# A change to a kernel

A Trainium2 kernel in raw Bass. Each change is traced through the code before it is run; then its result is given, and at the end why.

## The inputs

From the reference program:

~~~python
kernel_name = 'mk_lm_tower_d1_tok_ids512_r4_6e5a39'
~~~

The reference program's inputs, by name, type and shape:

~~~text
x: int32 [2, 1024]
mask_BS_i1_0: int32 [2, 1024]
itok_BS_0_999: int32 [2, 1024]
itok_BS_0_63: int32 [2, 1024]
mask_BS_i0_1: int32 [2, 1024]
mask_BS_b0_1: bool [2, 1024]
L0_tok_emb: float32 [128, 192]
L0_tok_Wq: float32 [2, 192, 192]
L0_tok_bq: float32 [2, 192]
L0_tok_Wk: float32 [2, 192, 192]
L0_tok_bk: float32 [2, 192]
L0_tok_Wv: float32 [2, 192, 192]
L0_tok_bv: float32 [2, 192]
L0_tok_Wo: float32 [2, 192, 192]
L0_tok_bo: float32 [2, 192]
L0_tok_W1: float32 [2, 768, 192]
L0_tok_b1: float32 [2, 768]
L0_tok_W2: float32 [2, 192, 768]
L0_tok_b2: float32 [2, 192]
L0_tok_g1: float32 [2, 192]
L0_tok_beta1: float32 [2, 192]
L0_tok_g2: float32 [2, 192]
L0_tok_beta2: float32 [2, 192]
L0_tok_gf: float32 [192]
L0_tok_betaf: float32 [192]
L0_tok_Wc: float32 [128, 192]
L0_tok_bc: float32 [128]
L0_attn_decay_logit: float32 [128]
L0_attn_W_out: float32 [128, 128]
L0_attn_b_out: float32 [128]
L0_attn_conv_w: float32 [128, 1, 5]
L0_attn_conv_b: float32 [128]
L0_attn_ln1_g: float32 [128]
L0_attn_ln1_b: float32 [128]
L0_attn_ln2_g: float32 [128]
L0_attn_ln2_b: float32 [128]
L0_attn_W1: float32 [256, 128]
L0_attn_b1: float32 [256]
L0_attn_W2: float32 [128, 256]
L0_attn_b2: float32 [128]
L0_ffn_Wg: float32 [128, 8]
L0_ffn_bg: float32 [8]
L0_ffn_W1: float32 [8, 128, 512]
L0_ffn_b1: float32 [8, 512]
L0_ffn_W2: float32 [8, 512, 128]
L0_ffn_b2: float32 [8, 128]
~~~

## The kernel

This version passes the check below. Parts that the changes do not touch are left out, as marked.

~~~python
from contextlib import ExitStack
import numpy as np
import concourse.bass as bass
from concourse import mybir
ALU = mybir.AluOpType
ACT = mybir.ActivationFunctionType
AX = mybir.AxisListType
F32 = mybir.dt.float32
BF16 = mybir.dt.bfloat16
F16 = mybir.dt.float16
I32 = mybir.dt.int32
U8 = mybir.dt.uint8
P = 128
B, T = 2, 1024
NB = T // P
CH = 512
NC = T // CH
BPC = CH // P
L, D, H, FF = 2, 192, 12, 768
DH = D // H
DLO, DHI = P, D - P
DM = 128
HID = 256
KC = 5
E, EH = 8, 512
EPS = 1e-5
# ... lines 27 to 40 left out
NT = (B * T + E * (P - 1)) // P
REGION = B * T + P
# ... lines 43 to 56 stand in the diff
ROW = U - LEAD
# ... lines 58 to 64 stand in the diff
        work_sems = []
        def sem(name, work=True):
            s = ctx.enter_context(nc.semaphore(name))
            if work:
                work_sems.append(s)
            return s
        ps = [ctx.enter_context(nc.psum_tensor(f"bank{i}", [P, CH], F32)) for i in range(8)]
# ... lines 72 to 92 left out
        idf = sb("idf", [P, P], F32)
# ... lines 94 to 96 left out
        colc = sb("colc", [P, 4], F32)
        bm = sb("bm", [P, D], F32)
        ones = sb("ones", [P, P], F32)
        onesb = sb("onesb", [P, P], BF16)
        epst = sb("epst", [P, 1], F32)
# ... lines 102 to 106 left out
        q0s = sb("q0s", [P, H, H], BF16)
# ... lines 108 to 128 left out
        cmv = sb("cmv", [P, 2, NB, 2], F32)
        cve = sb("cve", [P, 2, NB], F32)
        crs = sb("crs", [P, 2, NB], F32)
# ... lines 132 to 135 left out
        wos = sb("wos", [P, DM], F32)
        bo2s = sb("bo2s", [2, DM], F32)
        l12 = sb("l12", [P, 4], F32)
        aw1s = sb("aw1s", [P, HID], F32)
        ab1s = sb("ab1s", [P, 2], F32)
# ... lines 141 to 161 stand in the diff
                return layers.enter_context(nc.sbuf_tensor(name, shape, dt))
            stack = lsb("stack", [P, 2 * H, T], BF16)
# ... lines 164 to 167 left out
            hid = lsb("hid", [P, FF // P, CH], F32)
        h0 = sb("h0", [P, T], F32)
# ... lines 170 to 175 stand in the diff
            x1 = rsb("x1", T)
            st = rsb("st", T)
            d1 = rsb("d1", T)
# ... lines 179 to 198 stand in the diff
        pfull = hid[0:H, 0:4, :].rearrange("p (i a) b -> p i (a b)", i=2)
        padw = (ata[0:1, :], atb[0:1, :])
        arrive = sem("arrive", False)
        go = sem("go", False)
        spare = sem("spare", False)
# ... lines 204 to 214 stand in the diff
        e_relu = sem("e_relu", False)
        ey_mm = sem("ey_mm", False)
        o_ready = sem("o_ready", False)
        dest_ready = sem("dest_ready", False)
        o_out = [sem(f"o_out{i}", False) for i in range(OBUF)]
# ... lines 220 to 227 left out
        dve_own = sem("dve_own")
# ... lines 229 to 280 left out
        z_ready = sem("z_ready")
        z_mm = sem("z_mm")
        ln_out = sem("ln_out")
# ... lines 284 to 289 left out
        c_rstd = sem("c_rstd")
# ... lines 291 to 293 left out
        lg_mm = sem("lg_mm")
        lg_sub = sem("lg_sub")
# ... lines 296 to 301 stand in the diff
        assert last - first + 1 == len(work_sems)
        ROUNDS = 1 + L + 1
        class Link:
            def __init__(self, eng, own):
                self.eng, self.own, self.count = eng, own, 0
            def link(self, ins):
                self.count += 1
                ins.then_inc(self.own, 1)
                self.eng.wait_ge(self.own, self.count)
# ... lines 311 to 316 left out
        class Stages:
            def __init__(self, eng):
                self.eng, self.count = eng, 0
            def meet(self):
                self.arrive()
                self.pass_()
# ... lines 323 to 325 left out
            def pass_(self):
                self.eng.wait_ge(stage, 4 * self.count)
# ... lines 328 to 338 left out
        def blk(n, k=1):
            return slice(n * P, (n + k) * P)
        def nat_bank(v):
            return ps[v % 4] if v < LEAD else ps[v % 2]
        def half(b):
            return slice(b * HH, (b + 1) * HH)
        consts = [
            (idf[:, :], ident), (bandf[:, :, :], band), (colc[:, :], cols), (embs[:, :], emb),
            (lfa[:, :], lnf[0:DLO, :]), (lfb[0:DHI, :], lnf[DLO:D, :]),
# ... lines 348 to 354 stand in the diff
        @block.sync
        def _(sp):
            def load_qkv(l):
                w = wqkv[bass.ds(l, 1), :, :].rearrange("o k n -> (o k) n")
# ... lines 359 to 377 left out
            with sp.Fori(0, B) as b:
                sp.dma_start(idsi, x[bass.ds(b, 1), :].to_broadcast([P, T])).then_inc(ids_in, 16)
                sp.dma_start(padu[:, :], pad[bass.ds(b, 1), :]).then_inc(pad_in, 16)
# ... lines 381 to 384 left out
                with sp.Fori(0, L) as l:
                    sp.dma_start(stack[R_BIAS:R_MAX, 0:H, :].rearrange("p h t -> p (h t)"), qrows).then_inc(rows_in, 16)
                    sp.dma_start(stack[R_MAX:K_ALL, H:2 * H, :].rearrange("p h t -> p (h t)"), krows).then_inc(rows_in, 16)
# ... lines 388 to 397 left out
                    load_qkv(1 - l)
# ... lines 399 to 435 stand in the diff
                                            pattern=[[1, D]], channel_multiplier=-DH))
            ch.link(nc.gpsimd.affine_select(out=bm[:, :], in_=bm[:, :], compare_op=ALU.is_ge, fill=0.0, base=DH - 1,
# ... lines 438 to 447 left out
            def rstd_of_half(j, w, c):
# ... lines 449 to 451 left out
                nc.gpsimd.tensor_tensor(crs[:, w, cb], cve[:, w, cb], colc[:, 3:4].to_broadcast([P, BPC]),
                                        ALU.pow).then_inc(c_rstd, 1)
            with pool.Fori(0, B) as b:
                end_round(pool, b * ROUNDS, True)
                with pool.Fori(0, L) as l:
# ... lines 457 to 459 left out
                    for s in range(U + 18):
                        u = s - 1
                        if 0 <= u < U and u % SHARE != SHARE - 1:
# ... lines 463 to 466 left out
                            nc.gpsimd.tensor_tensor(p2[:, u % RING, 0:w], p32[:, u % RING, 0:w], p1[:, u % RING, 0:w],
                                                    ALU.subtract).then_inc(p2_pool, 1)
                        n, r = divmod(s, H)
                        for g, at in ((0, 4), (1, 10)):
                            if r == at and n < NB:
# ... lines 472 to 478 left out
                                nc.gpsimd.tensor_tensor(
                                    pvt[:, g, 0, :, :], v0b[:, half(g), :],
                                    eg[:, n % 4, half(g)].unsqueeze(2).to_broadcast([P, HH, DH]),
                                    ALU.mult).then_inc(pvg_ready, 1)
# ... lines 483 to 492 left out
                for j in range(2 * NC):
                    rstd_of_half(j, *divmod(j, NC))
                sg.meet()
                for j in range(NB, 2 * NB):
                    rstd_of(j)
# ... lines 498 to 510 stand in the diff
                pool.wait_ge(dest_ready, i + 1)
                pool.wait_ge(o_ready, i + 1)
                nc.gpsimd.indirect_dma_start(
                    out=flat, out_offset=bass.IndirectOffsetOnAxis(ap=dest[:, i:i + 1], axis=0),
                    in_=ot[:, i % OBUF, :], in_offset=None, bounds_check=B * T - 1, oob_is_err=False).then_inc(o_out[i % OBUF], 16)
            for i in range(OBUF):
                pool.wait_ge(o_out[i], 16 * ((NT - 1 - i) // OBUF + 1))
        @block.scalar
        def _(act):
# ... lines 520 to 527 left out
            def norm_out(j, k, dst, gb):
                act.wait_ge(z_mm, j + 1)
# ... lines 530 to 532 left out
                ins.then_inc(ln_out, 1)
            def norm_out_d(n):
                act.wait_ge(z_mm, NB + n + 1)
                nc.scalar.activation(xn[:, 2 + n * P:2 + (n + 1) * P], ps[4 + n % 2][:, 0:P], ACT.Identity,
                                     bias=l12[:, 1:2], scale=l12[:, 0:1]).then_inc(ln_out, 1)
            with act.Fori(0, B) as b:
# ... lines 539 to 543 left out
                with act.Fori(0, L) as l:
                    sg.restart()
                    for n in range(NB):
                        act.wait_ge(qk_mm, n + 1)
                        nc.scalar.activation(nat[:, n, :, 0:DH],
                                             ps[n % 2][:, 0:2 * D].rearrange("p (h d) -> p h d", d=DH),
                                             ACT.Copy).then_inc(qk_p1, 1)
                        act.wait_ge(v_mm, n + 1)
                        nc.scalar.activation(vst[:, n, :, 0:DH],
                                             ps[2 + n % 2][:, 0:D].rearrange("p (h d) -> p h d", d=DH),
                                             ACT.Copy).then_inc(v_p1, 1)
# ... lines 555 to 557 left out
                        nc.scalar.activation(nat[:, n, H:2 * H, K_ROWS[1][0]:K_ROWS[1][0] + DH], r[:, H:2 * H, :],
                                             ACT.Copy).then_inc(qk_p2, 1)
                        act.wait_ge(v_res, n + 1)
                        nc.scalar.activation(vst[:, n, :, DH:2 * DH],
                                             resv[:, n % 2, :].rearrange("p (h d) -> p h d", d=DH),
                                             ACT.Copy).then_inc(v_p2, 1)
# ... lines 564 to 568 left out
                    for s in range(-LEAD, U + 18):
# ... lines 570 to 592 left out
                        if 0 <= s < U:
# ... lines 594 to 597 left out
                            nc.scalar.activation(p32[:, s % RING, 0:w], ps[2 + s % 3][:, 0:w], ACT.Exp).then_inc(p32_ready, 1)
                            nc.scalar.activation(p1[:, s % RING, 0:w], ps[2 + s % 3][:, 0:w], ACT.Exp).then_inc(p1_ready, 1)
                        for n in range(NB):
                            if s == H * (n + 1) + 9 + 1:
# ... lines 602 to 604 left out
                                nc.scalar.activation(atb[0:DHI, n * P + t0:(n + 1) * P],
                                                     ps[5][0:DHI, 2 * P + t0:3 * P], ACT.Copy).then_inc(at_copied, 1)
                    sg.meet()
                    act.wait_ge(wrest_in, 128)
                    for kind, i in SEQ_C:
# ... lines 610 to 614 left out
                        if kind == "hid":
                            act.wait_ge(h_mm, i + 1)
                            c, m = divmod(i, FF // P)
                            if c:
                                act.wait_ge(y_mm, NB + BPC)
                            nc.scalar.activation(hid[:, m, :], ps[6 + i % 2][:, :], ACT.Relu).then_inc(h_relu, 1)
# ... lines 621 to 626 left out
                nc.scalar.activation(dcol[:, 1:2], dcol[:, 0:1], ACT.Exp, scale=-1.0).then_inc(act_own, 1)
                sg.meet()
                for c in range(NC):
                    act.wait_ge(h_sums, c + 1)
                    nc.scalar.activation(h0[:, c * CH:(c + 1) * CH], ps[c][:, :], ACT.Copy).then_inc(h0_kept, 1)
# ... lines 632 to 634 left out
                for n in range(NB):
                    act.wait_ge(z_mm, 2 * NB + n + 1)
                    nc.scalar.activation(ht[:, blk(n)], ps[4 + n % 2][:, 0:P], ACT.Identity, bias=l12[:, 3:4],
                                         scale=l12[:, 2:3]).then_inc(ln_out, 1)
                sg.meet()
                for i in range(NC * 2):
                    c, m = divmod(i, 2)
                    act.wait_ge(g_mm, i + 1)
                    nc.scalar.activation(gl[:, m * T + c * CH:m * T + (c + 1) * CH], ps[6 + i % 2][:, :], ACT.Gelu,
                                         bias=ab1s[:, m:m + 1]).then_inc(g_ready, 1)
# ... lines 645 to 663 stand in the diff
            sg = Stages(dve)
# ... lines 665 to 670 stand in the diff
                if wait:
# ... lines 672 to 680 left out
            with dve.Fori(0, B) as b:
                ch.restart()
                dve.wait_ge(ids_in, 16)
                nc.vector.tensor_scalar(oneh, idsi, colc[:, 0:1], None, ALU.is_equal).then_inc(onehot_ready, 1)
# ... lines 685 to 692 left out
                with dve.Fori(0, L) as l:
# ... lines 694 to 696 left out
                    nc.vector.tensor_scalar(wqb[0:DHI + 1, 0:D], wqb[0:DHI + 1, 0:D], 0.25, None,
                                            ALU.mult).then_inc(glob_ready, 1)
                    for n in range(NB):
# ... lines 700 to 702 left out
                        nc.vector.tensor_tensor(r, heads(ps[n % 2][:, 0:2 * D]), nat[:, n, :, 0:DH],
                                                ALU.subtract).then_inc(qk_res, 1)
                        dve.wait_ge(v_p1, n + 1)
                        nc.vector.tensor_tensor(rv, heads(ps[2 + n % 2][:, 0:D]), vst[:, n, :, 0:DH],
                                                ALU.subtract).then_inc(v_res, 1)
# ... lines 708 to 865 left out
                for c in range(NC):
                    dve.wait_ge(c_rstd, c + 1)
# ... lines 868 to 871 left out
                for n in range(NB):
                    dve.wait_ge(c_rstd, NC + n // BPC + 1)
                    if n >= 2:
                        dve.wait_ge(z_mm, NB + n - 1)
                    c_normed(1, n, x1, zt[:, n % 2, 0:DM]).then_inc(z_ready, 1)
                sg.meet()
                ch.link(nc.vector.tensor_scalar(d1, xn[:, 2:2 + T], dcol[:, 2:3], None, ALU.mult))
                nc.vector.tensor_tensor_scan(st, dcol[:, 3:4].to_broadcast([P, T]), d1, 0.0, ALU.mult,
                                             ALU.add).then_inc(s_ready, 1)
                for k in range(NB + 1):
# ... lines 882 to 885 left out
                    if k >= 1:
                        n = k - 1
                        if n >= 2:
                            dve.wait_ge(z_mm, 2 * NB + n - 1)
                        normed(NB + n, x1[:, blk(n)], zt[:, n % 2, 0:DM]).then_inc(z_ready, 1)
                sg.meet()
                for c in range(NC):
# ... lines 893 to 895 left out
                    ch.link(nc.vector.tensor_tensor(trow[:, c * BPC:(c + 1) * BPC, DM:2 * DM],
                                                    h0[:, cs].rearrange("p (n m) -> p n m", m=DM),
                                                    x1[:, cs].rearrange("p (n m) -> p n m", m=DM), ALU.add))
                    for n in range(c * BPC, (c + 1) * BPC):
                        ins = nc.vector.bn_stats(cst[:, n, :], trow[:, n, DM:2 * DM])
                    ch.link(ins)
# ... lines 902 to 994 stand in the diff
                                                   xt[:, k % XBUF, DM:2 * DM], ALU.mult, ALU.add).then_inc(o_ready, 1)
        @block.tensor
        def _(pe):
# ... lines 998 to 1002 left out
            def ln_transpose(j, zc, width):
                pe.wait_ge(z_ready, zc + 1)
                if zc >= 2:
                    pe.wait_ge(ln_out, zc - 1)
# ... lines 1007 to 1010 left out
                ins.then_inc(z_mm, 1)
            with pe.Fori(0, B) as b:
# ... lines 1013 to 1190 left out
                for n in range(NB + 2):
                    if n < NB:
                        if n >= 4:
                            pe.wait_ge(z_ready, n - 3)
                        mm(ps[n % 4][:, 0:P], xa[:, blk(n)], idf[:, :], start=True, stop=True)
                        mm(ps[n % 4][:, P:D], xb[0:DHI, blk(n)], idf[0:DHI, 0:DHI], start=True, stop=True).then_inc(y_mm, 1)
# ... lines 1197 to 1214 left out
                for n in range(NB + 2):
                    if n < NB:
                        y = ps[n % 4][:, 0:DM]
                        if n >= 4:
                            pe.wait_ge(z_ready, 2 * NB + n - 3)
                            convolve(n)
                        mm(y, st[:, blk(n)], wos[:, :], start=False, stop=False)
                        mm(y, ones[0:2, :], bo2s[:, :], start=False, stop=True).then_inc(y_mm, 1)
# ... lines 1223 to 1231 left out
                for n in range(NB):
                    c = n // BPC
                    if n % BPC == 0:
                        pe.wait_ge(g_ready, 2 * (c + 1))
                    y = ps[c][:, blk(n % BPC)]
                    for m in range(2):
                        mm(y, gl[:, m * T + n * P:m * T + (n + 1) * P], aw2s[:, m, :], start=m == 0, stop=False)
# ... lines 1239 to 1264 stand in the diff
                if 1 <= i <= NT:
                    k = i - 1
# ... lines 1267 to 1274 stand in the diff
                    e = pe.value_load(toi[0:1, 0, k:k + 1], min_val=0, max_val=E - 1)
                    pe.wait_ge(e_relu, k + 1)
                    if k >= 2:
                        pe.wait_ge(o_ready, k - 1)
                    for m in range(EH // P):
                        ins = mm(ps[4 + k % 2][:, 0:DM], eht[:, k % 2, m, :],
                                 mw2s[:, bass.ds(e, 1), m, :].rearrange("p o m -> p (o m)"), start=m == 0, stop=m == EH // P - 1)
                    ins.then_inc(ey_mm, 1)
# ... lines 1283 to 1308 left out
def kernel(**inputs):
# ... lines 1310 to 1320 left out
        return _np.concatenate([w, r], axis=1)
    def row(v):
        return v.reshape(1, -1)
    def columns(*vs):
        return _np.stack(vs, axis=-1)
# ... lines 1326 to 1328 left out
    cols = _np.zeros((P, 4), _np.float32)
    cols[:, 0] = _np.arange(P)
    cols[0:NPIECE, 1] = 1.0
    cols[R_FULL:R_MAX, 2] = 1.0
# ... lines 1333 to 1345 stand in the diff
        "w2": _np.transpose(g[t + "W2"], (0, 2, 1)),
        "rw": _np.stack([_np.concatenate([eye, g[t + "b2"][l][None, :]]) for l in range(L)]),
# ... lines 1348 to 1350 left out
        "ident": _np.eye(P, dtype=_np.float32), "band": _np.stack([low, high], axis=1), "cols": cols,
        "decay": g[a + "decay_logit"].reshape(-1, 1), "convw": g[a + "conv_w"].reshape(DM, KC),
        "wout": g[a + "W_out"].T, "bo2": _np.stack([g[a + "b_out"], g[a + "conv_b"]]),
        "ln12": columns(*(g[a + n] for n in ("ln1_g", "ln1_b", "ln2_g", "ln2_b"))),
# ... lines 1355 to 1362 stand in the diff
    nc = _bacc.Bacc("TRN2", target_bir_lowering=False, num_devices=1)
    held, args = {}, []
    for name, v in arrays.items():
        v = _np.ascontiguousarray(v)
# ... lines 1367 to 1373 left out
~~~

## The check

Each version is built for the chip and then run in the instruction-level simulator with its race detector on. The run must end, and the outputs must be finite and agree with the reference within bounds. A version can fail by a data race, a semaphore race, a deadlock, NaN or inf, wrong values, a read of memory that it has not written, or a refusal by the build. The simulator fills memory that was never written with NaN and refuses most reads of bytes that still belong to an earlier tile.

## Change 1, to the kernel above

~~~diff
--- before.py
+++ after.py
@@ -43,14 +43,15 @@
 ROWS = E * REGION
 RW = 2 * DM + 2
 NO_TOKEN = float(1 << 30)
-XBUF, OBUF = 4, 4
-RT_BEFORE, RT_BASE = 0, P
-RT_AGAIN = RT_BASE + E
-RT_STARTS = RT_AGAIN + E * NB
+XBUF, WBUF, OBUF = 4, 3, 4
+WB = EH + EH // P + DM
+RT_BASE = 0
+RT_STARTS = RT_BASE + E
 RT_TILE = RT_STARTS + B * NB
 RT_E = RT_TILE + NT
 RT_TOKEN = RT_E + E
-RT_WIDTH = RT_TOKEN + NB
+RT_PREFER = RT_TOKEN + NB
+RT_WIDTH = RT_PREFER + E
 SHARE = 6
 RING = 6
 U = NB * H
@@ -58,7 +59,7 @@
 def window(n):
     return [m for m in (n - 1, n, n + 1) if 0 <= m < NB]
 def program(nc, x, pad, emb, wqkv, wo, w1, w2, rw, lnl, lnf, wc, ident, band, cols, decay, convw, wout, bo2,
-            ln12, aw1, ab1, aw2, ab2, wg, bg, mw1, mb1, mw2, mb2, route, qrows, krows, out):
+            ln12, aw1, ab1, aw2, ab2, wg, bg, mwb, mw2, mb2, route, earlier, qrows, krows, out):
     with ExitStack() as ctx:
         def sb(name, shape, dt):
             return ctx.enter_context(nc.sbuf_tensor(name, shape, dt))
@@ -141,21 +142,23 @@
         aw2s = sb("aw2s", [P, 2, DM], F32)
         ab2s = sb("ab2s", [1, DM], F32)
         wgs = sb("wgs", [P, E], F32)
-        bgs = sb("bgs", [1, E], F32)
+        bgs = sb("bgs", [P, E], F32)
         rts = sb("rts", [P, RT_WIDTH], F32)
-        before = rts[:, RT_BEFORE:RT_BEFORE + P]
         base_of = rts[:, RT_BASE:RT_BASE + E]
-        again = rts[:, RT_AGAIN:RT_AGAIN + E * NB]
         starts = rts[:, RT_STARTS:RT_STARTS + B * NB]
         tile_no = rts[:, RT_TILE:RT_TILE + NT]
         e_no = rts[:, RT_E:RT_E + E]
         token = rts[:, RT_TOKEN:RT_TOKEN + NB]
-        gt = sb("gt", [P, 6, NB, E], F32)
-        gs = sb("gs", [P, 4, NB], F32)
-        seen = sb("seen", [P, E], F32)
-        rk = sb("rk", [P, 4, E * NB], F32)
+        prefer = rts[:, RT_PREFER:RT_PREFER + E]
+        before = sb("before", [P, P], BF16)
+        gt = sb("gt", [P, 5, NB, E], F32)
+        gs = sb("gs", [P, 3, NB], F32)
+        selb = sb("selb", [P, NB + 1, E], BF16)
+        rnk = sb("rnk", [P, 2, NB, E], F32)
+        seenb = sb("seenb", [P, E], F32)
         slotf = sb("slotf", [P, NB], F32)
         slot = sb("slot", [P, NB], I32)
+        zrow = sb("zrow", [P, RW], F32)
         xn = sb("xn", [P, T + KC - 1], F32)
         with ExitStack() as layers:
             def lsb(name, shape, dt):
@@ -170,6 +173,12 @@
         xm = sb("xm", [P, T], F32)
         trow = sb("trow", [P, NB, RW], F32)
         mw2s = sb("mw2s", [P, E, EH // P, DM], F32)
+        mwbs = sb("mwbs", [P, E, WB], F32)
+        tiles = sb("tiles", [P, 5, E], F32)
+        tmp = sb("tmp", [P, NT * E], F32)
+        tof = sb("tof", [P, 5, NT], F32)
+        toi = sb("toi", [P, 3, NT], I32)
+        tail = sb("tail", [P, E], I32)
         with ExitStack() as retention:
             def rsb(name, width):
                 return retention.enter_context(nc.sbuf_tensor(name, [P, width], F32))[:, :]
@@ -179,20 +188,12 @@
             gl = rsb("gl", 2 * T)
             ht = rsb("ht", T)
         xt = sb("xt", [P, XBUF, RW], F32)
-        w1t = sb("w1t", [P, XBUF, EH], F32)
-        b1t = sb("b1t", [P, XBUF, EH // P], F32)
-        b2t = sb("b2t", [P, XBUF, DM], F32)
+        wt = sb("wt", [P, WBUF, WB], F32)
         xtt = sb("xtt", [P, 2, P], F32)
         eht = sb("eht", [P, 2, EH // P, P], F32)
         yt = sb("yt", [P, 2, DM], F32)
         ot = sb("ot", [P, OBUF, DM], F32)
-        tiles = sb("tiles", [P, 4, E], F32)
-        tmp = sb("tmp", [P, NT * E], F32)
-        tof = sb("tof", [P, 5, NT], F32)
-        toi = sb("toi", [P, 3, NT], I32)
         dest = sb("dest", [P, NT], I32)
-        tail = sb("tail", [P, E], I32)
-        zrow = sb("zrow", [P, RW], F32)
         xs = nc.dram_tensor("xs", [ROWS, RW], F32, kind="Internal").ap()
         idsi = hid[:, 0:2, :].rearrange("p a b -> p (a b)").bitcast(I32)
         oneh = hid[:, 2:4, :].rearrange("p a b -> p (a b)")
@@ -204,11 +205,9 @@
         const_in = sem("const_in", False)
         setup = sem("setup", False)
         scattered = sem("scattered", False)
-        table_ready = sem("table_ready", False)
-        tail_ready = sem("tail_ready", False)
-        tail_out = sem("tail_out", False)
         moe_own = sem("moe_own", False)
         xt_in = [sem(f"xt_in{i}", False) for i in range(XBUF)]
+        w_copied = sem("w_copied", False)
         xt_mm = sem("xt_mm", False)
         xt_copied = sem("xt_copied", False)
         e_mm = sem("e_mm", False)
@@ -296,6 +295,8 @@
         lg_exp = sem("lg_exp")
         sel_ready = sem("sel_ready")
         rank_mm = sem("rank_mm")
+        tail_ready = sem("tail_ready")
+        tail_out = sem("tail_out")
         slot_ready = sem("slot_ready")
         mw_in = sem("mw_in")
         first, last = min(s.num for s in work_sems), max(s.num for s in work_sems)
@@ -348,7 +349,7 @@
             (wca[:, :], wc[0:DLO, :]), (wcb[0:DHI + 1, :], wc[DLO:D + 1, :]),
             (dcol[:, 0:1], decay), (cw[:, :], convw), (wos[:, :], wout), (bo2s[:, :], bo2),
             (l12[:, :], ln12), (aw1s[:, :], aw1), (ab1s[:, :], ab1), (aw2s[:, :, :], aw2), (ab2s[:, :], ab2),
-            (wgs[:, :], wg), (bgs[:, :], bg), (rts[:, :], route),
+            (wgs[:, :], wg), (bgs[:, :], bg.to_broadcast([P, E])), (rts[:, :], route), (before[:, :], earlier),
         ]
         early = 10
         block = ctx.enter_context(nc.Block())
@@ -399,37 +400,31 @@
                     sp.wait_ge(wqkv_in, 32)
                     sp.wait_ge(wrest_in, 128)
                     end_round(sp, b * ROUNDS + 1 + l)
+                sp.dma_start(mwbs[:, :, 0:EH + EH // P], mwb).then_inc(mw_in, 16)
                 sp.dma_start(mw2s[:, :, :, :], mw2).then_inc(mw_in, 16)
-                sp.wait_ge(mw_in, 16)
+                sp.dma_start(mwbs[:, :, EH + EH // P:WB], mb2.unsqueeze(0).to_broadcast([P, E, DM])).then_inc(mw_in, 16)
+                sp.wait_ge(mw_in, 48)
+                sp.wait_ge(tail_ready, 1)
+                for e in range(E):
+                    row = sp.value_load(tail[0:1, e:e + 1], min_val=0, max_val=ROWS - P)
+                    sp.dma_start(xs[bass.ds(row, P), :], zrow[:, :]).then_inc(tail_out, 16)
+                sp.wait_ge(tail_out, 16 * E)
                 end_round(sp, b * ROUNDS + 1 + L)
-            sp.wait_ge(tail_ready, 1)
-            for e in range(E):
-                row = sp.value_load(tail[0:1, e:e + 1], min_val=0, max_val=ROWS - P)
-                sp.dma_start(xs[bass.ds(row, P), :], zrow[:, :]).then_inc(tail_out, 16)
-            sp.wait_ge(tail_out, 16 * E)
             sp.wait_ge(scattered, 16 * B * NB)
-            sp.wait_ge(table_ready, 1)
             for i in range(NT):
-                e = sp.value_load(toi[0:1, 0, i:i + 1], min_val=0, max_val=E - 1)
                 row = sp.value_load(toi[0:1, 1, i:i + 1], min_val=0, max_val=ROWS - P)
                 if i >= XBUF:
                     sp.wait_ge(xt_mm, i - XBUF + 1)
-                    sp.wait_ge(e_relu, i - XBUF + 1)
                     sp.wait_ge(o_ready, i - XBUF + 1)
                     sp.wait_ge(dest_ready, i - XBUF + 1)
                 sp.dma_start(xt[:, i % XBUF, :], xs[bass.ds(row, P), :]).then_inc(xt_in[i % XBUF], 16)
-                sp.dma_start(w1t[:, i % XBUF, :],
-                             mw1[bass.ds(e, 1), :, :].rearrange("o k n -> (o k) n")).then_inc(xt_in[i % XBUF], 16)
-                sp.dma_start(b1t[:, i % XBUF, :],
-                             mb1[bass.ds(e, 1), :, :].rearrange("o k n -> (o k) n")).then_inc(xt_in[i % XBUF], 16)
-                sp.dma_start(b2t[:, i % XBUF, :],
-                             mb2[bass.ds(e, 1), :].to_broadcast([P, DM])).then_inc(xt_in[i % XBUF], 16)
         @block.gpsimd
         def _(pool):
             ch = Link(pool, pool_own)
             sg = Stages(pool)
             for t, value in ((xb[DHI:DHI + 1, :], 1.0), (atb[DHI:DHI + 1, :], 1.0), (ones[:, :], 1.0), (onesb[:, :], 1.0),
-                             (q0s[:, :, :], 0.0), (epst[:, :], EPS), (xn[:, :], 0.0), (bm[:, :], 1.0), (seen[:, :], 0.0),
+                             (q0s[:, :, :], 0.0), (epst[:, :], EPS), (xn[:, :], 0.0), (bm[:, :], 1.0), (zrow[:, :], 0.0),
+                             (selb[:, :, :], 0.0),
                              (vst[:, :, :, 3 * DH:VW], 1.0)):
                 ch.link(nc.gpsimd.memset(t, value))
             ch.link(nc.gpsimd.affine_select(out=bm[:, :], in_=bm[:, :], compare_op=ALU.is_ge, fill=0.0, base=0,
@@ -498,13 +493,12 @@
                 sg.meet()
                 for c in range(NC):
                     rstd_of_half(2 * NC + c, 0, c)
-                sg.meet()
-                pool.wait_ge(slot_ready, 1)
-                for n in range(NB):
-                    nc.gpsimd.indirect_dma_start(
-                        out=xs[:, :], out_offset=bass.IndirectOffsetOnAxis(ap=slot[:, n:n + 1], axis=0),
-                        in_=trow[:, n, :], in_offset=None).then_inc(scattered, 16)
-                sg.meet()
+                for c in range(NC):
+                    pool.wait_ge(slot_ready, c + 1)
+                    for n in range(c * BPC, (c + 1) * BPC):
+                        nc.gpsimd.indirect_dma_start(
+                            out=xs[:, :], out_offset=bass.IndirectOffsetOnAxis(ap=slot[:, n:n + 1], axis=0),
+                            in_=trow[:, n, :], in_offset=None).then_inc(scattered, 16)
                 end_round(pool, b * ROUNDS + 1 + L, True)
             flat = out.rearrange("b t m -> (b t) m")
             for i in range(NT):
@@ -645,19 +639,26 @@
                 for n in range(NB):
                     act.wait_ge(z_mm, 3 * NB + n + 1)
                     nc.scalar.activation(xm[:, blk(n)], ps[4 + n % 2][:, 0:P], ACT.Copy).then_inc(ln_out, 1)
-                sg.meet()
-                act.wait_ge(lg_sub, 1)
-                nc.scalar.activation(gt[:, 2, :, :], gt[:, 1, :, :], ACT.Exp).then_inc(lg_exp, 1)
-                sg.meet()
+                for c in range(NC):
+                    act.wait_ge(lg_sub, c + 1)
+                    hb = slice(c * BPC, (c + 1) * BPC)
+                    nc.scalar.activation(gt[:, 2, hb, :], gt[:, 1, hb, :], ACT.Exp).then_inc(lg_exp, 1)
                 end_round(act, b * ROUNDS + 1 + L)
-            for i in range(NT):
-                act.wait_ge(e_mm, i + 1)
-                if i >= 2:
-                    act.wait_ge(ey_mm, i - 1)
-                for m in range(EH // P):
-                    ins = nc.scalar.activation(eht[:, i % 2, m, :], ps[2 + i % 2][:, blk(m)], ACT.Relu,
-                                               bias=b1t[:, i % XBUF, m:m + 1])
-                ins.then_inc(e_relu, 1)
+            for i in range(NT + 1):
+                if i < NT:
+                    act.wait_ge(xt_mm, i + 1)
+                    if i >= 2:
+                        act.wait_ge(e_mm, i - 1)
+                    nc.scalar.activation(xtt[:, i % 2, :], ps[i % 2][:, 0:P], ACT.Copy).then_inc(xt_copied, 1)
+                if i >= 1:
+                    k = i - 1
+                    act.wait_ge(e_mm, k + 1)
+                    if k >= 2:
+                        act.wait_ge(ey_mm, k - 1)
+                    for m in range(EH // P):
+                        ins = nc.scalar.activation(eht[:, k % 2, m, :], ps[2 + k % 2][:, blk(m)], ACT.Relu,
+                                                   bias=wt[:, k % WBUF, EH + m:EH + m + 1])
+                    ins.then_inc(e_relu, 1)
         @block.vector
         def _(dve):
             ch = Link(dve, dve_own)
@@ -665,6 +666,7 @@
             dve.wait_ge(const_in, 16 * len(consts))
             for k in range(KC):
                 nc.vector.tensor_scalar(diag[:, k, :], idf[:, :], cw[:, k:k + 1], None, ALU.mult)
+            nc.vector.tensor_copy(seenb[:, :], base_of)
             dve.drain().then_inc(setup, 1)
             dve.wait_ge(setup, 5)
             def stats(j, src, wait=True):
@@ -902,93 +904,92 @@
                     for n in range(c * BPC, (c + 1) * BPC):
                         ins = nc.vector.bn_aggr(cmv[:, 0, n, :], cst[:, n, :])
                     ins.then_inc(c_stats, 1)
-                for n in range(NB):
-                    dve.wait_ge(c_rstd, 2 * NC + n // BPC + 1)
-                    nc.vector.tensor_scalar(trow[:, n, 0:DM], trow[:, n, DM:2 * DM], cmv[:, 0, n, 0:1], crs[:, 0, n:n + 1],
-                                            ALU.subtract, ALU.mult).then_inc(z_ready, 1)
-                sg.meet()
-                dve.wait_ge(lg_mm, 1)
-                ch.link(nc.vector.tensor_copy(gt[:, 0, :, :], ps[0][:, 0:NB * E].rearrange("p (n e) -> p n e", e=E)))
-                ch.link(nc.vector.tensor_reduce(gs[:, 0, :], gt[:, 0, :, :], AX.X, ALU.max))
-                top = gs[:, 0, :].unsqueeze(2).to_broadcast([P, NB, E])
-                nc.vector.tensor_tensor(gt[:, 1, :, :], gt[:, 0, :, :], top, ALU.subtract).then_inc(lg_sub, 1)
-                ch.link(nc.vector.tensor_tensor(gt[:, 3, :, :], gt[:, 0, :, :], top, ALU.is_equal))
-                for e in range(E):
-                    ins = nc.vector.tensor_scalar(gt[:, 4, :, e], gt[:, 3, :, e], float(E - e), None, ALU.mult)
-                ch.link(ins)
-                ch.link(nc.vector.tensor_reduce(gs[:, 1, :], gt[:, 4, :, :], AX.X, ALU.max))
-                nc.vector.tensor_tensor(gt[:, 5, :, :], gt[:, 4, :, :],
-                                        gs[:, 1, :].unsqueeze(2).to_broadcast([P, NB, E]), ALU.is_equal).then_inc(sel_ready, 1)
-                by_e = "p (e n) -> p e n"
+                    dve.wait_ge(c_rstd, 2 * NC + c + 1)
+                    for n in range(c * BPC, (c + 1) * BPC):
+                        nc.vector.tensor_scalar(trow[:, n, 0:DM], trow[:, n, DM:2 * DM], cmv[:, 0, n, 0:1],
+                                                crs[:, 0, n:n + 1], ALU.subtract, ALU.mult).then_inc(z_ready, 1)
                 nc.vector.tensor_copy(trow[:, :, 2 * DM + 1].bitcast(I32), token)
-                dve.wait_ge(lg_exp, 1)
-                ch.link(nc.vector.tensor_reduce(gs[:, 2, :], gt[:, 2, :, :], AX.X, ALU.add))
-                nc.vector.reciprocal(trow[:, :, 2 * DM], gs[:, 2, :])
-                dve.wait_ge(rank_mm, 1)
-                inside = ps[1][:, 0:NB * E].rearrange("p (n e) -> p e n", e=E)
-                counts = ps[1][:, NB * E:2 * NB * E].rearrange("p (n e) -> p e n", e=E)
-                cnt, cum, at = (rk[:, i, :].rearrange(by_e, n=NB) for i in range(3))
-                ch.link(nc.vector.tensor_copy(cnt, counts))
-                ch.link(nc.vector.tensor_tensor(rk[:, 3, 0:E], cnt[:, :, 0], seen[:, :], ALU.add))
-                ch.link(nc.vector.tensor_tensor(at, inside, cnt, ALU.subtract))
-                ch.link(nc.vector.tensor_copy(cnt[:, :, 0], rk[:, 3, 0:E]))
-                ch.link(nc.vector.tensor_tensor_scan(rk[:, 1, :], again, rk[:, 0, :], 0.0, ALU.mult, ALU.add))
-                ch.link(nc.vector.tensor_tensor(at, at, cum, ALU.add))
-                ch.link(nc.vector.tensor_tensor(at, at, base_of.unsqueeze(2).to_broadcast([P, E, NB]), ALU.add))
-                ch.link(nc.vector.tensor_tensor(at, at, gt[:, 5, :, :].rearrange("p n e -> p e n"), ALU.mult))
-                ch.link(nc.vector.tensor_reduce(slotf[:, :], rk[:, 2, :].rearrange("p (e n) -> p n e", n=NB), AX.X, ALU.add))
-                nc.vector.tensor_copy(seen[:, :], cum[:, :, NB - 1])
                 nc.vector.tensor_scalar(token, token, float(T), None, ALU.add)
-                nc.vector.tensor_copy(slot[:, :], slotf[:, :]).then_inc(slot_ready, 1)
-                sg.meet()
+                def each(t):
+                    return t.unsqueeze(1).to_broadcast([P, BPC, E])
+                for c in range(NC):
+                    hb = slice(c * BPC, (c + 1) * BPC)
+                    g = [gt[:, i, hb, :] for i in range(5)]
+                    dve.wait_ge(lg_mm, c + 1)
+                    ch.link(nc.vector.tensor_tensor(
+                        g[0], ps[2 + c][:, 0:BPC * E].rearrange("p (n e) -> p n e", e=E), each(bgs[:, :]),
+                        ALU.add))
+                    ch.link(nc.vector.tensor_reduce(gs[:, 0, hb], g[0], AX.X, ALU.max))
+                    top = gs[:, 0, hb].unsqueeze(2).to_broadcast([P, BPC, E])
+                    ch.link(nc.vector.tensor_tensor(g[3], g[0], top, ALU.is_equal))
+                    ch.link(nc.vector.tensor_tensor(g[4], g[3], each(prefer), ALU.mult))
+                    ch.link(nc.vector.tensor_reduce(gs[:, 1, hb], g[4], AX.X, ALU.max))
+                    nc.vector.tensor_tensor(selb[:, hb, :], g[4], gs[:, 1, hb].unsqueeze(2).to_broadcast([P, BPC, E]),
+                                            ALU.is_equal).then_inc(sel_ready, 1)
+                    nc.vector.tensor_tensor(g[1], g[0], top, ALU.subtract).then_inc(lg_sub, 1)
+                    dve.wait_ge(lg_exp, c + 1)
+                    ch.link(nc.vector.tensor_reduce(gs[:, 2, hb], g[2], AX.X, ALU.add))
+                    nc.vector.reciprocal(trow[:, hb, 2 * DM], gs[:, 2, hb])
+                    dve.wait_ge(rank_mm, c + 1)
+                    ch.link(nc.vector.tensor_tensor(
+                        rnk[:, 0, hb, :], ps[6 + c][:, 0:BPC * E].rearrange("p (n e) -> p n e", e=E),
+                        each(seenb[:, :]), ALU.add))
+                    ch.link(nc.vector.tensor_tensor(rnk[:, 1, hb, :], rnk[:, 0, hb, :], selb[:, hb, :], ALU.mult))
+                    ch.link(nc.vector.tensor_reduce(slotf[:, hb], rnk[:, 1, hb, :], AX.X, ALU.add))
+                    nc.vector.tensor_copy(slot[:, hb], slotf[:, hb]).then_inc(slot_ready, 1)
+                ch.link(nc.vector.tensor_tensor(seenb[:, :], ps[6 + NC - 1][:, BPC * E:(BPC + 1) * E], seenb[:, :], ALU.add))
+                nc.vector.tensor_copy(tail[:, :], seenb[:, :]).then_inc(tail_ready, 1)
+                ch.link(nc.vector.tensor_tensor(tiles[:, 4, :], seenb[:, :], base_of, ALU.subtract))
+                count = tiles[:, 4, :]
+                over = tmp[:, 0:E * B * NB].rearrange("p (e k) -> p e k", e=E)
+                ch.link(nc.vector.tensor_tensor(over, count.unsqueeze(2).to_broadcast([P, E, B * NB]),
+                                                starts.unsqueeze(1).to_broadcast([P, E, B * NB]), ALU.is_gt))
+                ch.link(nc.vector.tensor_reduce(tiles[:, 0, :], over, AX.X, ALU.add))
+                ch.link(nc.vector.memset(tiles[:, 3, :], 1.0))
+                ch.link(nc.vector.tensor_tensor_scan(tiles[:, 1, :], tiles[:, 3, :], tiles[:, 0, :], 0.0, ALU.mult, ALU.add))
+                ch.link(nc.vector.tensor_tensor(tiles[:, 2, :], tiles[:, 1, :], tiles[:, 0, :], ALU.subtract))
+                by_tile = tmp[:, :].rearrange("p (i e) -> p i e", e=E)
+                def each_tile(t):
+                    return t.unsqueeze(2).to_broadcast([P, NT, E])
+                def each_e(t):
+                    return t.unsqueeze(1).to_broadcast([P, NT, E])
+                ch.link(nc.vector.tensor_scalar(tof[:, 1, :], tile_no, tiles[:, 1, E - 1:E], None, ALU.min))
+                ch.link(nc.vector.tensor_tensor(by_tile, each_tile(tof[:, 1, :]), each_e(tiles[:, 1, :]), ALU.is_gt))
+                ch.link(nc.vector.tensor_reduce(tof[:, 0, :], by_tile, AX.X, ALU.add))
+                ch.link(nc.vector.tensor_copy(toi[:, 0, :], tof[:, 0, :]))
+                ch.link(nc.vector.tensor_tensor(by_tile, each_tile(tof[:, 0, :]), each_e(e_no), ALU.is_equal))
+                ch.link(nc.vector.tensor_tensor(by_tile, by_tile, each_e(tiles[:, 2, :]), ALU.mult))
+                ch.link(nc.vector.tensor_reduce(tof[:, 4, :], by_tile, AX.X, ALU.add))
+                ch.link(nc.vector.tensor_tensor(tof[:, 1, :], tof[:, 1, :], tof[:, 4, :], ALU.subtract))
+                ch.link(nc.vector.tensor_scalar(tof[:, 1, :], tof[:, 1, :], -1.0, float(P), ALU.add, ALU.mult))
+                ch.link(nc.vector.scalar_tensor_tensor(tof[:, 2, :], tof[:, 0, :], float(REGION), tof[:, 1, :], ALU.mult,
+                                                       ALU.add))
+                ch.link(nc.vector.tensor_copy(toi[:, 1, :], tof[:, 2, :]))
+                ch.link(nc.vector.tensor_tensor(by_tile, each_tile(tof[:, 0, :]), each_e(e_no), ALU.is_equal))
+                ch.link(nc.vector.tensor_tensor(by_tile, by_tile, each_e(count), ALU.mult))
+                ch.link(nc.vector.tensor_reduce(tof[:, 3, :], by_tile, AX.X, ALU.add))
+                ch.link(nc.vector.tensor_tensor(tof[:, 4, :], tile_no, tof[:, 4, :], ALU.subtract))
+                ch.link(nc.vector.tensor_scalar(tof[:, 4, :], tof[:, 4, :], -1.0, float(P), ALU.add, ALU.mult))
+                ch.link(nc.vector.tensor_tensor(tof[:, 3, :], tof[:, 3, :], tof[:, 4, :], ALU.subtract))
+                ch.link(nc.vector.tensor_scalar(tof[:, 3, :], tof[:, 3, :], colc[:, 0:1], NO_TOKEN, ALU.is_le, ALU.mult))
+                nc.vector.tensor_copy(toi[:, 2, :], tof[:, 3, :])
                 end_round(dve, b * ROUNDS + 1 + L)
             mo = Link(dve, moe_own)
-            mo.link(nc.vector.memset(zrow[:, :], 0.0))
-            mo.link(nc.vector.tensor_tensor(tiles[:, 3, :], seen[:, :], base_of, ALU.add))
-            nc.vector.tensor_copy(tail[:, :], tiles[:, 3, :]).then_inc(tail_ready, 1)
-            over = tmp[:, 0:E * B * NB].rearrange("p (e k) -> p e k", e=E)
-            mo.link(nc.vector.tensor_tensor(over, seen[:, :].unsqueeze(2).to_broadcast([P, E, B * NB]),
-                                            starts.unsqueeze(1).to_broadcast([P, E, B * NB]), ALU.is_gt))
-            mo.link(nc.vector.tensor_reduce(tiles[:, 0, :], over, AX.X, ALU.add))
-            mo.link(nc.vector.memset(tiles[:, 3, :], 1.0))
-            mo.link(nc.vector.tensor_tensor_scan(tiles[:, 1, :], tiles[:, 3, :], tiles[:, 0, :], 0.0, ALU.mult, ALU.add))
-            mo.link(nc.vector.tensor_tensor(tiles[:, 2, :], tiles[:, 1, :], tiles[:, 0, :], ALU.subtract))
-            by_tile = tmp[:, :].rearrange("p (i e) -> p i e", e=E)
-            def each_tile(t):
-                return t.unsqueeze(2).to_broadcast([P, NT, E])
-            def each_e(t):
-                return t.unsqueeze(1).to_broadcast([P, NT, E])
-            mo.link(nc.vector.tensor_scalar(tof[:, 1, :], tile_no, tiles[:, 1, E - 1:E], None, ALU.min))
-            mo.link(nc.vector.tensor_tensor(by_tile, each_tile(tof[:, 1, :]), each_e(tiles[:, 1, :]), ALU.is_gt))
-            mo.link(nc.vector.tensor_reduce(tof[:, 0, :], by_tile, AX.X, ALU.add))
-            mo.link(nc.vector.tensor_copy(toi[:, 0, :], tof[:, 0, :]))
-            mo.link(nc.vector.tensor_tensor(by_tile, each_tile(tof[:, 0, :]), each_e(e_no), ALU.is_equal))
-            mo.link(nc.vector.tensor_tensor(by_tile, by_tile, each_e(tiles[:, 2, :]), ALU.mult))
-            mo.link(nc.vector.tensor_reduce(tof[:, 4, :], by_tile, AX.X, ALU.add))
-            mo.link(nc.vector.tensor_tensor(tof[:, 1, :], tof[:, 1, :], tof[:, 4, :], ALU.subtract))
-            mo.link(nc.vector.tensor_scalar(tof[:, 1, :], tof[:, 1, :], -1.0, float(P), ALU.add, ALU.mult))
-            mo.link(nc.vector.scalar_tensor_tensor(tof[:, 2, :], tof[:, 0, :], float(REGION), tof[:, 1, :], ALU.mult, ALU.add))
-            nc.vector.tensor_copy(toi[:, 1, :], tof[:, 2, :]).then_inc(table_ready, 1)
-            mo.link(nc.vector.tensor_tensor(by_tile, each_tile(tof[:, 0, :]), each_e(e_no), ALU.is_equal))
-            mo.link(nc.vector.tensor_tensor(by_tile, by_tile, each_e(seen[:, :]), ALU.mult))
-            mo.link(nc.vector.tensor_reduce(tof[:, 3, :], by_tile, AX.X, ALU.add))
-            mo.link(nc.vector.tensor_tensor(tof[:, 4, :], tile_no, tof[:, 4, :], ALU.subtract))
-            mo.link(nc.vector.tensor_scalar(tof[:, 4, :], tof[:, 4, :], -1.0, float(P), ALU.add, ALU.mult))
-            mo.link(nc.vector.tensor_tensor(tof[:, 3, :], tof[:, 3, :], tof[:, 4, :], ALU.subtract))
-            mo.link(nc.vector.tensor_scalar(tof[:, 3, :], tof[:, 3, :], colc[:, 0:1], NO_TOKEN, ALU.is_le, ALU.mult))
-            mo.link(nc.vector.tensor_copy(toi[:, 2, :], tof[:, 3, :]))
-            for i in range(NT + 1):
+            for i in range(NT + 2):
                 if i < NT:
+                    e = dve.value_load(toi[0:1, 0, i:i + 1], min_val=0, max_val=E - 1)
+                    if i >= WBUF:
+                        dve.wait_ge(e_relu, i - WBUF + 1)
+                    nc.vector.tensor_copy(wt[:, i % WBUF, :],
+                                          mwbs[:, bass.ds(e, 1), :].rearrange("p o n -> p (o n)")).then_inc(w_copied, 1)
                     dve.wait_ge(xt_mm, i + 1)
-                    if i >= 2:
-                        dve.wait_ge(e_mm, i - 1)
-                    nc.vector.tensor_copy(xtt[:, i % 2, :], ps[i % 2][:, 0:P]).then_inc(xt_copied, 1)
                     nc.vector.tensor_tensor(dest[:, i:i + 1], xt[:, i % XBUF, RW - 1:RW].bitcast(I32), toi[:, 2, i:i + 1],
                                             ALU.bitwise_or).then_inc(dest_ready, 1)
-                if i >= 1:
-                    k = i - 1
+                if i >= 2:
+                    k = i - 2
                     dve.wait_ge(ey_mm, k + 1)
-                    mo.link(nc.vector.tensor_tensor(yt[:, k % 2, :], ps[4 + k % 2][:, 0:DM], b2t[:, k % XBUF, :], ALU.add))
+                    mo.link(nc.vector.tensor_tensor(yt[:, k % 2, :], ps[4 + k % 2][:, 0:DM], wt[:, k % WBUF, WB - DM:WB],
+                                                    ALU.add))
                     if k >= OBUF:
                         dve.wait_ge(o_out[k % OBUF], 16 * (k // OBUF))
                     nc.vector.scalar_tensor_tensor(ot[:, k % OBUF, :], yt[:, k % 2, :], xt[:, k % XBUF, 2 * DM:2 * DM + 1],
@@ -1239,26 +1240,34 @@
                     ins = mm(y, ones[0:1, :], ab2s[:, :], start=False, stop=True)
                     if n % BPC == BPC - 1:
                         ins.then_inc(mlp_mm, 1)
-                for n in range(NB):
-                    pe.wait_ge(z_ready, 3 * NB + n + 1)
-                    if n >= 2:
-                        pe.wait_ge(ln_out, 3 * NB + n - 1)
-                    nc.tensor.transpose(ps[4 + n % 2][:, 0:P], trow[:, n, 0:DM], idf[:, :]).then_inc(z_mm, 1)
-                sg.meet()
-                for n in range(NB):
-                    mm(ps[0][:, n * E:(n + 1) * E], xm[:, blk(n)], wgs[:, :], start=True, stop=False)
-                    ins = mm(ps[0][:, n * E:(n + 1) * E], ones[0:1, :], bgs[:, :], start=False, stop=True)
-                ins.then_inc(lg_mm, 1)
-                pe.wait_ge(sel_ready, 1)
-                sel = gt[:, 5, :, :].rearrange("p n e -> p (n e)")
-                mm(ps[1][:, 0:NB * E], before, sel, start=True, stop=True)
-                mm(ps[1][:, NB * E:2 * NB * E], ones[:, :], sel, start=True, stop=True).then_inc(rank_mm, 1)
-                sg.meet()
+                for n in range(NB + 1):
+                    if n < NB:
+                        pe.wait_ge(z_ready, 3 * NB + n + 1)
+                        if n >= 2:
+                            pe.wait_ge(ln_out, 3 * NB + n - 1)
+                        nc.tensor.transpose(ps[4 + n % 2][:, 0:P], trow[:, n, 0:DM], idf[:, :]).then_inc(z_mm, 1)
+                    if n >= 1:
+                        k = n - 1
+                        pe.wait_ge(ln_out, 3 * NB + k + 1)
+                        ins = mm(ps[2 + k // BPC][:, (k % BPC) * E:(k % BPC + 1) * E], xm[:, blk(k)], wgs[:, :], start=True, stop=True)
+                        if k % BPC == BPC - 1:
+                            ins.then_inc(lg_mm, 1)
+                def groups(c, a, z):
+                    return ps[6 + c][:, (a - c * BPC) * E:(z - c * BPC) * E]
+                def again(m, k):
+                    return selb[:, m:m + 1, :].to_broadcast([P, k, E])
+                for c in range(NC):
+                    pe.wait_ge(sel_ready, c + 1)
+                    a, z = c * BPC, (c + 1) * BPC + c
+                    ins = mm(groups(c, a, z), before[:, :], selb[:, a:z, :].rearrange("p n e -> p (n e)"), start=True, stop=False)
+                    for m in range(z - 1):
+                        lo = max(m + 1, a)
+                        ins = mm(groups(c, lo, z), onesb[:, :], again(m, z - lo), start=False, stop=m == z - 2)
+                    ins.then_inc(rank_mm, 1)
                 end_round(pe, b * ROUNDS + 1 + L)
-            pe.wait_ge(table_ready, 1)
             for i in range(NT + 2):
                 if i < NT:
-                    pe.wait_ge(xt_in[i % XBUF], 64 * (i // XBUF + 1))
+                    pe.wait_ge(xt_in[i % XBUF], 16 * (i // XBUF + 1))
                     if i >= 2:
                         pe.wait_ge(xt_copied, i - 1)
                     nc.tensor.transpose(ps[i % 2][:, 0:P], xt[:, i % XBUF, 0:DM], idf[:, :]).then_inc(xt_mm, 1)
@@ -1267,8 +1276,9 @@
                     pe.wait_ge(xt_copied, k + 1)
                     if k >= 2:
                         pe.wait_ge(e_relu, k - 1)
+                    pe.wait_ge(w_copied, k + 1)
                     for m in range(EH // P):
-                        ins = mm(ps[2 + k % 2][:, blk(m)], w1t[:, k % XBUF, blk(m)], xtt[:, k % 2, :], start=True, stop=True)
+                        ins = mm(ps[2 + k % 2][:, blk(m)], wt[:, k % WBUF, blk(m)], xtt[:, k % 2, :], start=True, stop=True)
                     ins.then_inc(e_mm, 1)
                 if i >= 2:
                     k = i - 2
@@ -1333,13 +1343,12 @@
     cols[:, 3] = -0.5
     eye = _np.eye(D, dtype=_np.float32)
     route = _np.zeros((P, RT_WIDTH), _np.float32)
-    route[:, RT_BEFORE:RT_BEFORE + P] = p < q
     route[:, RT_BASE:RT_BASE + E] = REGION * _np.arange(E)
-    route[:, RT_AGAIN:RT_AGAIN + E * NB] = _np.arange(E * NB) % NB != 0
     route[:, RT_STARTS:RT_STARTS + B * NB] = P * _np.arange(B * NB)
     route[:, RT_TILE:RT_TILE + NT] = _np.arange(1, NT + 1)
     route[:, RT_E:RT_E + E] = _np.arange(E)
     route[:, RT_TOKEN:RT_TOKEN + NB] = P * _np.arange(NB)[None, :] + _np.arange(P)[:, None]
+    route[:, RT_PREFER:RT_PREFER + E] = E - _np.arange(E)
     arrays = {
         "x": g["x"], "pad": g["mask_BS_b0_1"].view(_np.int32), "emb": g[t + "emb"],
         "wqkv": cat(["Wq", "Wk", "Wv"], ["bq", "bk", "bv"]), "wo": cat(["Wo"], ["bo"]), "w1": cat(["W1"], ["b1"]),
@@ -1355,8 +1364,9 @@
         "aw1": g[a + "W1"].T, "ab1": g[a + "b1"].reshape(2, P).T,
         "aw2": g[a + "W2"].T.reshape(2, P, DM).transpose(1, 0, 2), "ab2": row(g[a + "b2"]),
         "wg": g[f + "Wg"], "bg": row(g[f + "bg"]),
-        "mw1": g[f + "W1"], "mb1": g[f + "b1"].reshape(E, EH // P, P).transpose(0, 2, 1),
+        "mwb": _np.concatenate([g[f + "W1"].transpose(1, 0, 2), g[f + "b1"].reshape(E, EH // P, P).transpose(2, 0, 1)], axis=2),
         "mw2": g[f + "W2"].reshape(E, EH // P, P, DM).transpose(2, 0, 1, 3), "mb2": g[f + "b2"], "route": route,
+        "earlier": (p < q).astype(_mybir.dt.np(_mybir.dt.bfloat16)),
         "qrows": _np.repeat([[1], [1], [0], [0]], H * T, axis=1).astype(_mybir.dt.np(_mybir.dt.bfloat16)),
         "krows": _np.ones((3, H * T), _mybir.dt.np(_mybir.dt.bfloat16)),
     }
~~~

### Trace

1. The diff in order.
- Constants: `WBUF = 3`, `WB = 512+4+128 = 644`; the `RT_*` table is repacked.
- `bgs` becomes [P, E]; `before` is now its own bf16 tensor. New: `selb` (NB+1 columns), `rnk`, `seenb`. `zrow` becomes persistent.
- `mwbs` is resident; `tiles`, `tmp`, `tof`, `toi`, `tail` move ahead of `retention`; `wt` replaces `w1t`, `b1t`, `b2t`.
- Semaphores: `table_ready` goes, `w_copied` comes, and `tail_ready` and `tail_out` become work semaphores.
- SP: three weight loads, with tail zeroing inside the round. Pool: two memsets; scatter by halves, two meets gone.
- ACT: Exp by halves, two meets gone; it takes over the `xtt` copy.
- DVE: routing by halves, tile table inside the round, weight copies in the expert loop.
- PE: logits in ps[2], ps[3]; ranks in ps[6], ps[7].
- Host: `mwb`, `earlier`, `prefer`.

2. Space. Persistent bytes per partition: rts 255 to 71 words (-736), before +256, gt -256, gs -32, selb +144, rnk against rk -512, zrow +1032. The net is -104, so the layer phase does not grow. The retention phase gains 20608 (mwbs) and 1664 (160+736+460+276+32). It reuses the closed `layers` space, where stack (49152) and hid (12288) lived along with tensors left out. Its printed members are h0 4096, xm 4096, trow 8256, mw2s 16384, plus these and 24 KiB of retention, about 78 KiB. The layer total cannot be formed; nothing printed shows an overflow.

3. Barriers. Each `pass_` waits `4 * self.count`, so the four engines must lose the same number of meets. Pool loses two, ACT two (around Exp), DVE two (after the normalisation and after `slot_ready`), PE two. Counts agree.

4. What did the first removed meet order? DVE now writes half 0 of trow, waits `c_rstd` 2*NC+1, increments `z_ready`, then takes half 1. The `mlp_mm` of half 1 comes from PE, whose MLP loop needs only `g_ready`. Pool supplies `c_rstd` from `c_stats` in the same order. No cycle. For k=0 PE waits `ln_out` 3*NB+1, the first xm copy; for k=7, 3*NB+8. ACT copies after `z_mm`, which PE issues one step ahead of the logits. RAW on xm closed.

5. Banks. Are ps[2] and ps[3] free? Their last printed use is the convolution output `ps[n % 4]`, separated from this stage by meets. k=0..3 write ps[2], k=4..7 ps[3]; DVE reads ps[2] after `lg_mm` 1 while PE may write ps[3]. ps[6] and ps[7] were read by Gelu, and PE waited `g_ready` 4 before the transposes. Rank half 0 uses ps[6], half 1 ps[7]. The Trainium skill makes a collision a matter of the same bank and quadrant; no pair meets here.

6. Rank arithmetic. c=0: a=0, z=4; `before` writes 32 columns with start. m=0,1,2 add ones times selb[m] to groups m+1..3; stop at m=2=z-2. c=1: a=4, z=9; 40 columns, m=0..7, lo=max(m+1,4); m=7 adds only to group 8. Group 8 has the zero column of `selb` plus all eight counts, the batch total. DVE reads it as `ps[7][:, 32:40]`. Group 0 of ps[6] receives no stop: does that matter? The Trainium skill says last_mm behaves as 0x0, and the later matmuls without first_mm add where bits are set. Bits of all 32 or 40 columns were set by the first matmul. Correct sums; 0/1 in bf16 with fp32 accumulation is exact.

7. Operand form: `again` is [P, k, E] with step 0 against a 2-D output of k*E elements. Counts match (c=0, m=0: 24 and 24); it is a moving-operand free pattern with partitions on dim 0. The `mm` helper is left out. `before`, `onesb`, `selb` are all bf16. DVE sums have one PSUM input and one SBUF input, legal.

8. Who writes selb column 8? Pool memset, linked, before the setup DVE waits for (`setup`, 5). Columns 0..7 are written by DVE with `sel_ready`; c=0 reads only 0:4 while DVE may write 4:8. Disjoint. DVE's own read of selb follows `rank_mm`, which follows `sel_ready`.

9. Selection: prefer=8-e, so ties pick the lowest expert as before. slot = rank + seenb, and seenb starts at `base_of` and gains the batch total after both halves. Batch 1 starts from base+count. Correct.

10. DVE to ACT: `lg_sub` c+1, Exp, `lg_exp` c+1. ACT has eight xm copies first; they need only PE transposes and DVE work already issued. PE waits `sel_ready` after all logits. No cycle. DVE's unlinked reciprocal into trow precedes three linked operations and the `slot_ready` copy, so its completion precedes the scatter: VectorE is a strict FIFO, and the skill's DRAIN passage has an intervening op clear the stale read. Token: the copy reads `token`, then the adjacent `tensor_scalar` adds T in place. This is a WAR with no wait or drain between the two; element order is the same, with the earlier reader ahead, which speaks for the values only. No stale read results.

11. Tail zeroing now runs in both batches. Batch 0 zeros rows base+count to +127, batch 1 scatters over them. SP waits `tail_out` 128 before `end_round`, so zeros land before the overwrite. Within a batch scatters go below base+count and zeros start there: disjoint, even though unordered. Largest row: base + 2048 = ROWS-128 for e=7, inside the bound. `tail` is written by DVE with `tail_ready` and read after that wait. `zrow` is set up before. Both semaphores are declared between `rank_mm` and `slot_ready`, keeping the work range contiguous, and are fully waited before the round end.

12. `scattered` against trow reuse in the next round: the wait, if any, lies in the left-out `end_round(pool, ..., True)`; the scatter still precedes it. The printed change removes Pool's `sg.meet()` there, but not the `end_round`.

13. Weights: three DMAs total 48, waited as 48. mwb is [P, E, 516], b1 column m at 512+m, b2 at 516..643 = WB-DM. The three destinations tile the 644 columns and mw2s. The program parameter order mwb, mw2, mb2, route, earlier matches the dict. const_in follows `len(consts)`.

14. `toi` readers: PE and SP now rely on the `end_round` that follows the table instead of `table_ready`, and DVE's read of `toi[:, 2, :]` relies on it instead of `mo.link`. The body is left out; it is the same handover by which memory of `layers` is reused between engines. tiles/toi lie outside `retention`, so xt and wt cannot overlay them. NT=23; tmp has 184 words, and 128 are used for `over`. Counts use seenb-base.

15. Expert ring. DVE i=0..2 fill wt slots 0,1,2. i=3 waits `e_relu` 1: tile 0's W1 and bias are done; its b2 was read by DVE in iteration 2 (k=0). Middle i=10: slot 1, `e_relu` 8 frees tile 7, b2 of tile 7 read at iteration 9. Last i=22: slot 1, `e_relu` 20 frees tile 19; then i=23,24 finish k=21,22.

16. Other rings. PE waits `w_copied` k+1 before matmul, ACT's bias follows through `e_mm`. ACT writes xtt slot i%2 after `e_mm` i-1. PE transposes into ps[i%2] after `xt_copied` i-1. The xt reload waits `xt_mm`, `o_ready`, `dest_ready` i-3, covering all remaining readers; 16 per slot visit matches one DMA.

17. Deadlock, i=10: DVE waits `xt_mm` 11, having done k=7 (`o_ready` 8). SP needs `o_ready` 7 for xt 10. PE iteration 9 needs `w_copied` 9, `e_relu` 8, `o_ready` 6; ACT iteration 8 supplies relu 7 after `e_mm` 8. ACT iteration 9 needs `e_mm` 8. All are available, so the chain advances.

18. Weighing: no printed line yields a fault. The riskiest new access is the DVE overwrite of wt, closed by `dve.wait_ge(e_relu, i - WBUF + 1)` together with the `mo.link` wait after the k=i-3 read. Remaining doubt sits in the unseen `mm` and `end_round` bodies, and the space total. The forecast is a pass.

Verdict before the run: it passes the check (chance of passing: 80 in 100).

### Result

The version passed the check. It also gave the right result on a Trainium2 chip.

## Why change 1 passed

A near version failed with a data race:

~~~text
PsumBankConflict: PSUM bank conflict (core 0): PE WRITE(bank2) and the earlier DVE READ(bank2) both use PSUM bank 2, partitions 0-31, and nothing orders them: the earlier instruction is DVE instruction #1008 and engine PE is only synchronized with DVE instructions through #1003.
Prior Instruction I-3542 : DVE TensorTensor wait:S[lg_mm]>=1 out=[dt.float32@gt_set:[[320, 128], [1, 32]]] in=[dt.float32@bank2_set:[[512, 128], [1, 32]], dt.float32@bgs_set:[[8, 128], [0, 4], [1, 8]]] op=AluOpType.add  update:S[dve_own]++1
[cut]
~~~

From that version to this one (the hunks that bear on the fault; 7 others are left out):

~~~diff
--- before.py
+++ after.py
@@ -920,5 +918,5 @@
                     dve.wait_ge(lg_mm, c + 1)
                     ch.link(nc.vector.tensor_tensor(
-                        g[0], ps[2][:, c * BPC * E:(c + 1) * BPC * E].rearrange("p (n e) -> p n e", e=E), each(bgs[:, :]),
+                        g[0], ps[2 + c][:, 0:BPC * E].rearrange("p (n e) -> p n e", e=E), each(bgs[:, :]),
                         ALU.add))
                     ch.link(nc.vector.tensor_reduce(gs[:, 0, hb], g[0], AX.X, ALU.max))
@@ -1252,9 +1250,9 @@
                         k = n - 1
                         pe.wait_ge(ln_out, 3 * NB + k + 1)
-                        ins = mm(ps[2][:, k * E:(k + 1) * E], xm[:, blk(k)], wgs[:, :], start=True, stop=True)
+                        ins = mm(ps[2 + k // BPC][:, (k % BPC) * E:(k % BPC + 1) * E], xm[:, blk(k)], wgs[:, :], start=True, stop=True)
                         if k % BPC == BPC - 1:
                             ins.then_inc(lg_mm, 1)
-                def groups(a, z):
-                    return ps[3][:, a * E:z * E]
+                def groups(c, a, z):
+                    return ps[6 + c][:, (a - c * BPC) * E:(z - c * BPC) * E]
                 def again(m, k):
                     return selb[:, m:m + 1, :].to_broadcast([P, k, E])
~~~

The easiest place to break is the overlap between PE and DVE while the logits are computed. DVE starts half 0 at `dve.wait_ge(lg_mm, 1)`, while PE goes straight on to the logits of k=4..7. Nothing makes PE wait for DVE's read of half 0.

The split into banks keeps this right: PE writes `ps[2 + k // BPC]` and DVE reads `ps[2 + c]`. Half 0 is therefore read from bank 2 while half 1 goes to bank 3.

The near version put all eight groups in `ps[2]`. Its message names a PE write of bank 2 against DVE #1008, the TensorTensor that waits `S[lg_mm]>=1` and reads 32 columns. The PE instruction is not named. It is likely the k=4 matmul. #1003 fits the `z_ready` producer of n=5, if waits are not numbered, and PE has waited on that one when it issues k=4.

Disjoint columns do not help. The message and the Trainium skill's PSUM page agree that bank and quadrant decide.

The rank banks differ from this. Even in the shared `ps[3]`, PE's half 1 waits `sel_ready` 2, and DVE increments that only after the linked read of half 0. Moving ranks to `ps[6 + c]` is not what cures the reported pair.

The trace in hindsight. The forecast was right. Step 5 decided it: DVE reads ps[2] after `lg_mm` 1 "while PE may write ps[3]", which is exactly the pair that the near version put in one bank. Step 18 ranked the `wt` overwrite as riskiest; that access is also closed, by `e_relu` and by the `mo.link` wait after the read of k=i-3 in an earlier DVE iteration. One remark in step 8 is false, though harmless: DVE cannot write `selb` 4:8 while PE's c=0 rank matmuls read 0:4, because DVE waits `rank_mm` 1 before it starts half 1. Steps 2, 7, 12 and 14 rested partly on left-out lines: the space total, the `mm` helper and `end_round`. The result settles for this version that the tensors fit, that the step-0 operand builds, and that the check finds no race in reusing `trow` or reading `toi` without `table_ready`.

To carry over. When a stage is cut into halves so that DVE can read the first while PE still writes the second, check that the halves lie in different PSUM banks or that PE waits for DVE's read. Disjoint columns of one bank and quadrant are not enough.
